# A change to a kernel

A Trainium2 kernel in Tile for eight cores. Each change is traced through the code before it is run; then its result is given, and at the end why.

## The inputs

From the reference program:

~~~python
kernel_name = 'mk_seq_postln_d1_jaxref_r4_b7ea01'
~~~

The reference program's inputs, by name, type and shape, before any split over the cores:

~~~text
L0_attn_x: bfloat16 [8, 1024, 256]
L0_attn_W_qkv: bfloat16 [16, 256, 48]
L0_attn_W_out: bfloat16 [16, 16, 256]
L0_ffn_mix_kernel: bfloat16 [3, 256]
L0_ffn_W1: bfloat16 [9, 256, 64]
L0_ffn_b1: bfloat16 [9, 64]
L0_ffn_W2: bfloat16 [9, 64, 256]
L0_ffn_b2: bfloat16 [9, 256]
L0_ffn_Wo1: bfloat16 [256, 64]
L0_ffn_bo1: bfloat16 [64]
L0_ffn_Wo2: bfloat16 [64, 9]
L0_ffn_bo2: bfloat16 [9]
L0_ffn_gamma: bfloat16 [256]
L0_ffn_beta: bfloat16 [256]
~~~

## The kernel

This version passes the check below.

~~~python
from contextlib import ExitStack
from concourse import mybir
F = mybir.dt.float32
BF = mybir.dt.bfloat16
FR = mybir.dt.float32r
I32 = mybir.dt.int32
AF = mybir.ActivationFunctionType
ALU = mybir.AluOpType
AX = mybir.AxisListType
ET = mybir.EngineType
S, D, NH, H, NP, DM = 1024, 256, 16, 16, 9, 64
CHUNKS = [(0, 25, [0, 1, 2]), (25, 24, [3, 4, 5]), (49, 15, [6, 7])]
LNBLK = [100, 128, 120]
EPS = 1e-5
NEG = -1e30
SAFE = 240.0
def input_shard_spec():
    return {"L0_attn_x": (("core_a", "core_b", "hbm"), None, None)}
def units_of_head():
    return [(kb, q) for kb in range(8) for q in range(2 * kb, 16)]
def runs_of(units):
    runs = []
    for i, (kb, q) in enumerate(units):
        if runs and runs[-1][1] == kb:
            runs[-1][3] += 1
        else:
            runs.append([i, kb, q, 1])
    return runs
def kernel(tc, ins, outs):
    nc = tc.nc
    with (
        tc.sbuf_pool(name="const", bufs=1) as cp,
        tc.sbuf_pool(name="work", bufs=2) as wp,
        tc.sbuf_pool(name="work4", bufs=4) as wq,
        tc.sbuf_pool(name="prob", bufs=5) as pp,
        ExitStack() as main,
    ):
        body(tc, nc, ins, outs[0], cp, wp, wq, pp, main)
def body(tc, nc, ins, out, cp, wp, wq, pp, main):
    x = ins["L0_attn_x"]
    mm = nc.tensor.matmul
    dve, pool, act = nc.vector, nc.gpsimd, nc.scalar
    ps = {}
    def misc(shape, dt=F):
        return ps["m"].tile(shape, dt, name="misc", tag="misc")
    x_sb = cp.tile([128, 8, D], BF, name="x_sb")
    xr = x[0].rearrange("(t p) d -> p t d", p=128)
    wraw = cp.tile([128, 2, 16, 48], BF, name="wraw")
    Wq = ins["L0_attn_W_qkv"]
    for i in range(2):
        nc.sync.dma_start(out=x_sb[:, 4 * i:4 * i + 4, :], in_=xr[:, 4 * i:4 * i + 4, :])
    for n0, n1 in ((0, 2), (2, 8)):
        for v in range(2):
            for dc in range(2):
                a, e = 8 * v + n0, 8 * v + n1
                nc.sync.dma_start(out=wraw[:, dc, a:e], in_=Wq[a:e, dc * 128:(dc + 1) * 128, :].rearrange("n p c -> p n c"))
    ld = nc.sync.dma_start
    w1b = cp.tile([128, 2, NP, DM], BF, name="w1b")
    wo1b = cp.tile([128, 2, DM], BF, name="wo1b")
    for v in range(2):
        ld(out=w1b[:, v], in_=ins["L0_ffn_W1"][:, v * 128:(v + 1) * 128, :].rearrange("n p m -> p n m"))
    ld(out=wo1b[:], in_=ins["L0_ffn_Wo1"].rearrange("(v p) m -> p v m", p=128))
    wo_sb = cp.tile([128, 2, D], BF, name="wo_sb")
    ld(out=wo_sb[:], in_=ins["L0_attn_W_out"].rearrange("n h d -> (n h) d").rearrange("(c p) d -> p c d", p=128))
    mkT = cp.tile([128, 2, 3], BF, name="mkT")
    for v in range(2):
        ld(out=mkT[:, v, :], in_=ins["L0_ffn_mix_kernel"][:, v * 128:(v + 1) * 128].rearrange("t p -> p t"))
    w2 = cp.tile([128, 5, D], BF, name="w2")
    w2f = ins["L0_ffn_W2"].rearrange("n m d -> (n m) d")
    ld(out=w2[:, 0:4, :], in_=w2f[0:512, :].rearrange("(i p) d -> p i d", p=128))
    ld(out=w2[0:64, 4, :], in_=w2f[512:576, :])
    ld(out=w2[64:73, 4, :], in_=ins["L0_ffn_b2"][:, :])
    b1b = cp.tile([128, 5], BF, name="b1b")
    b1f = ins["L0_ffn_b1"][:, :].flatten()
    ld(out=b1b[:, 0:4], in_=b1f[0:512].rearrange("(i p) -> p i", p=128))
    ld(out=b1b[0:64, 4:5], in_=b1f[512:576].unsqueeze(1))
    bo1b = cp.tile([64, 1], BF, name="bo1b")
    ld(out=bo1b[:], in_=ins["L0_ffn_bo1"][:].unsqueeze(1))
    wo2b = cp.tile([64, NP], BF, name="wo2b")
    ld(out=wo2b[:], in_=ins["L0_ffn_Wo2"][:, :])
    bo2b = cp.tile([1, NP], BF, name="bo2b")
    ld(out=bo2b[:], in_=ins["L0_ffn_bo2"][:].unsqueeze(0))
    gam = cp.tile([128, D], BF, name="gam")
    ld(out=gam[:], in_=ins["L0_ffn_gamma"][:].partition_broadcast(128))
    bet = cp.tile([1, D], BF, name="bet")
    ld(out=bet[:], in_=ins["L0_ffn_beta"][:].unsqueeze(0))
    warm = cp.tile([128, 512], BF, name="warm")
    dve.memset(warm[:], 0.0)
    idf = cp.tile([128, 128], F, name="idf")
    pool.memset(idf[:], 1.0)
    pool.affine_select(idf[:], idf[:], pattern=[[-1, 128]], compare_op=ALU.is_equal, fill=0.0, base=0, channel_multiplier=1)
    idb = cp.tile([128, 128], BF, name="idb")
    pool.memset(idb[:], 1.0)
    pool.affine_select(idb[:], idb[:], pattern=[[-1, 128]], compare_op=ALU.is_equal, fill=0.0, base=0, channel_multiplier=1)
    tiny = cp.tile([1, 2], F, name="tiny")
    act.activation(tiny[:], warm[0:1, 0:2], AF.Exp)
    head = tc.psum_pool(name="ps_head", bufs=6, reuse_waits="tile")
    ps["m"] = head.__enter__()
    warmp = tc.psum_pool(name="ps_warm", bufs=1, reuse_waits="tile")
    warmp_pool = warmp.__enter__()
    pw0 = warmp_pool.tile([128, 512], F, name="warmps")
    def keep_warm(n):
        for _ in range(n):
            mm(pw0[:], lhsT=warm[:, 0:128], rhs=warm[:], start=True, stop=True)
    keep_warm(4)
    idf4 = idf.rearrange("p (j c) -> p j c", c=32)
    mq = cp.tile([128, 1], F, name="mq")
    dve.tensor_reduce(mq[:], idf4[:, :, 0:16], axis=AX.XY, op=ALU.add)
    kone = cp.tile([128, 1], F, name="kone")
    dve.tensor_reduce(kone[:], idf4[:, :, 16:18], axis=AX.XY, op=ALU.add)
    blk = cp.tile([128, 4], BF, name="blk")
    with nc.allow_low_precision("sums of zeros and one 1"):
        dve.tensor_reduce(blk[:], idf4[:, :, :], axis=AX.X, op=ALU.add)
    negm = cp.tile([128, 128], BF, name="negm")
    pool.memset(negm[:], 0.0)
    pool.affine_select(negm[:], negm[:], pattern=[[-1, 128]], compare_op=ALU.is_ge, fill=NEG, base=0, channel_multiplier=1)
    e64 = cp.tile([128, 2, 32], BF, name="e64")
    with nc.allow_low_precision("sums of zeros and one 1"):
        dve.tensor_tensor(e64.rearrange("p h c -> p (h c)"), idb[:, 0:64], idb[:, 64:128], op=ALU.add)
    vs = cp.tile([128, 8, 16, 32], BF, name="vs")
    pool.memset(vs[:, :, :, 16:32].bitcast(F), 0.0)
    pool.memset(vs[:, :, :, 16:17], 1.0)
    sel = cp.tile([128, 2, 17], BF, name="sel")
    pool.memset(sel[:], 0.0)
    for j in range(4):
        pool.tensor_copy(sel[32 * j:32 * j + 17, j % 2, :], idb[32 * j:32 * j + 17, 32 * j:32 * j + 17])
    mdc = [cp.tile([128, 128], BF, name=f"mdc{i}") for i in range(len(CHUNKS))]
    def mask_step(ci):
        q0, w, _ = CHUNKS[ci]
        gx = wp.tile([128, 2, 2, 32], BF, name="gx", tag="gx")
        dve.memset(gx[:], 0.0)
        for h in range(2):
            dve.tensor_copy(gx[:, :, h, 0:w], idb[:, 64 * h + q0:64 * h + q0 + w].unsqueeze(1).to_broadcast([128, 2, w]))
        pm = misc([128, 128])
        mm(pm[:], lhsT=gx.rearrange("p u h c -> p (u h c)"), rhs=negm[:], start=True, stop=True)
        dve.tensor_copy(mdc[ci][:], pm[:])
    xT = cp.tile([128, 2, S], BF, name="xT")
    for hf in range(2):
        for v in range(2):
            pt = misc([128, 512], BF)
            for t in range(4):
                nc.tensor.transpose(pt[:, t * 128:(t + 1) * 128], x_sb[:, 4 * hf + t, v * 128:(v + 1) * 128], idb[:])
            (dve.tensor_copy, act.copy)[v](xT[:, v, hf * 512:(hf + 1) * 512], pt[:])
        keep_warm(2)
    wqk = cp.tile([128, 2, 4, 2, 4, 32], BF, name="wqk")
    def prep_w(eng, g):
        for c in range(2):
            for u in range(2):
                eng.tensor_copy(
                    wqk[:, :, g, c, 2 * u:2 * u + 2, :],
                    wraw.rearrange("p d (v g u) c -> p d g u v c", v=2, u=2)[:, :, g, u, :, 16 * c:16 * c + 32],
                )
    prep_w(dve, 0)
    qT = [cp.tile([128, S], BF, name=f"qT{g}") for g in range(4)]
    kT = [cp.tile([128, S], BF, name=f"kT{g}") for g in range(4)]
    qz = [[cp.tile([128, S], BF, name=f"qz{g}_{v}") for v in range(2)] for g in range(4)]
    mv2 = cp.tile([128, 2], F, name="mv2")
    for v in range(2):
        dve.tensor_reduce(mv2[:, v:v + 1], idf.rearrange("p (u v c) -> p v u c", v=2, c=32)[:, v], axis=AX.XY, op=ALU.add)
    def split_q(eng, g, h):
        for v in range(2):
            eng.tensor_scalar(qz[g][v][:, h], qT[g][:, h], mv2[:, v:v + 1], None, op0=ALU.mult)
    sq = [cp.tile([128, 2, S], BF, name=f"sq{i}") for i in range(2)]
    def proj(g, c, hf, p):
        for v in range(2):
            mm(p, lhsT=wqk[:, v, g, c].rearrange("p j c -> p (j c)"), rhs=xT[:, v, hf * 512:(hf + 1) * 512], start=(v == 0), stop=(v == 1))
    def evac_qk(g, c, hf, p):
        o = (qT, kT)[c][g][:, hf * 512:(hf + 1) * 512]
        if c == 0:
            act.activation(o, p, AF.Identity, scale=mq[:, 0:1])
        else:
            dve.tensor_scalar(o, p, mq[:, 0:1], kone[:, 0:1], op0=ALU.mult, op1=ALU.add)
    def norms(nrm, i0, i1, g):
        for i in range(i0, i1):
            mm(nrm[:, i, :], lhsT=sq[g % 2][:, i // 8, (i % 8) * 128:(i % 8 + 1) * 128], rhs=blk[:], start=True, stop=True)
    def square(g, hf):
        h = slice(hf * 512, (hf + 1) * 512)
        dve.tensor_tensor(sq[g % 2][:, 0, h], qT[g][:, h], qT[g][:, h], op=ALU.mult)
        dve.tensor_tensor(sq[g % 2][:, 1, h], kT[g][:, h], kT[g][:, h], op=ALU.mult)
    m1 = cp.tile([128, 4], F, name="m1")
    flags = [cp.tile([1, 1], I32, name=f"flag{i}") for i in range(2)]
    def set_max(g, nrm):
        dve.tensor_reduce(m1[:, g:g + 1], nrm.rearrange("p i j -> p (i j)"), axis=AX.X, op=ALU.max)
    def set_flag(i):
        pf = misc([2, 128])
        mm(pf[:], lhsT=m1[:, 2 * i:2 * i + 2], rhs=idf[:], start=True, stop=True)
        pf2 = wp.tile([2, 1], F, name="pf2", tag="pf2")
        dve.tensor_reduce(pf2[:], pf[:], axis=AX.X, op=ALU.max)
        pg = misc([1, 2])
        mm(pg[:], lhsT=pf2[:], rhs=idf[0:2, 0:2], start=True, stop=True)
        m2 = wp.tile([1, 1], F, name="m2", tag="m2")
        dve.tensor_reduce(m2[:], pg[:], axis=AX.X, op=ALU.max)
        dve.tensor_scalar(flags[i][:], m2[:], SAFE, None, op0=ALU.is_gt)
    def guard(i):
        rv = nc.values_load(flags[i][0:1, 0:1], engines={ET.PE, ET.DVE}, min_val=0, max_val=1,
                            skip_runtime_bounds_check_because="the result of a comparison, compared with 1 and not used as an address")
        with tc.If(rv == 1):
            for g in (2 * i, 2 * i + 1):
                mx = wp.tile([128, 8, 4], F, name="gmx", tag="gmx")
                mt = wp.tile([128, 1], F, name="gmt", tag="gmt")
                for j in range(4):
                    for qb in range(8):
                        n = 128 * qb + 128
                        for c in range(0, n, 512):
                            e = min(n, c + 512)
                            ps = misc([128, 512])
                            mm(ps[:, 0:e - c], lhsT=qT[g][32 * j:32 * j + 16, qb * 128:(qb + 1) * 128], rhs=kT[g][32 * j:32 * j + 16, c:e],
                               start=True, stop=True, tile_position=(32 * j, 0))
                            if e == n:
                                dve.tensor_tensor(ps[:, n - 128 - c:n - c], ps[:, n - 128 - c:n - c], negm[:], op=ALU.add)
                            dve.tensor_reduce(mx[:, qb, j:j + 1] if c == 0 else mt[:], ps[:, 0:e - c], axis=AX.X, op=ALU.max)
                            if c:
                                dve.tensor_tensor(mx[:, qb, j:j + 1], mx[:, qb, j:j + 1], mt[:], op=ALU.max)
                rr = wp.tile([128, 8, 4, 32], BF, name="grr", tag="grr")
                dve.memset(rr[:], 0.0)
                dve.tensor_scalar(rr[:, :, :, 16], mx[:], -1.0, None, op0=ALU.mult)
                dve.scalar_tensor_tensor(rr[:, :, :, 17], mx[:], -1.0, rr[:, :, :, 16], op0=ALU.mult, op1=ALU.subtract)
                for qb in range(8):
                    pt = misc([128, 128], BF)
                    nc.tensor.transpose(pt[:], rr[:, qb].rearrange("p j c -> p (j c)"), idb[:])
                    dve.tensor_tensor(qT[g][:, qb * 128:(qb + 1) * 128], qT[g][:, qb * 128:(qb + 1) * 128], pt[:], op=ALU.add)
                split_q(dve, g, slice(0, S))
    def proj_v(tt):
        p = misc([128, 2, 256])
        vps.append(p)
        for i in range(2):
            t = 2 * tt + i
            for v in range(2):
                mm(p[:, i, :], lhsT=xT[:, v, t * 128:(t + 1) * 128], rhs=wraw[:, v, :, 32:48], start=(v == 0), stop=(v == 1))
    def evac_v(t):
        (act.copy, dve.tensor_copy)[t // 2 % 2](
            vs[:, t, :, 0:16].rearrange("p (g u v) h -> p v (g u) h", u=2, v=2),
            vps[t // 2][:, t % 2].rearrange("p (v a h) -> p v a h", v=2, h=16),
        )
    vps = []
    prep_w(dve, 1)
    prep_w(pool, 2)
    prep_w(pool, 3)
    for g in range(2):
        for hf in range(2):
            h = slice(hf * 512, (hf + 1) * 512)
            for c in range(2):
                p = misc([128, 512])
                proj(g, c, hf, p[:])
                act.activation((qT, kT)[c][g][:, h], p[:], AF.Identity, scale=mq[:, 0:1], **(dict(bias=kone[:, 0:1]) if c else {}))
            square(g, hf)
            split_q(dve, g, h)
    nrm = warmp_pool.tile([128, 2, 16, 4], F, name="nrm")
    proj_v(0)
    norms(nrm[:, 0], 0, 16, 0)
    mask_step(0)
    proj_v(1)
    keep_warm(3)
    norms(nrm[:, 1], 0, 16, 1)
    dve.tensor_reduce(m1[:, 0:2], nrm.rearrange("p g i j -> p g (i j)"), axis=AX.X, op=ALU.max)
    proj_v(2)
    keep_warm(2)
    set_flag(0)
    for t in (0, 1, 2, 3):
        evac_v(t)
    proj_v(3)
    for t in (4, 5, 6, 7):
        evac_v(t)
    keep_warm(4)
    warmp.__exit__(None, None, None)
    head.__exit__(None, None, None)
    for k, nb in (("s", 2), ("b", 1), ("m", 3)):
        ps[k] = main.enter_context(tc.psum_pool(name=f"ps_{k}", bufs=nb, reuse_waits="tile"))
    guard(0)
    w1 = cp.tile([128, 2, NP * DM], FR, name="w1")
    pool.tensor_copy(w1[:], w1b.rearrange("p v n m -> p v (n m)"))
    wo1 = cp.tile([128, 2, DM], FR, name="wo1")
    pool.tensor_copy(wo1[:], wo1b[:])
    idr = cp.tile([128, 128], FR, name="idr")
    pool.tensor_copy(idr[:], idf[:])
    dg = cp.tile([128, 2, 3, 128], FR, name="dg")
    mkf = cp.tile([128, 2, 3], F, name="mkf")
    pool.tensor_copy(mkf[:], mkT[:])
    for v in range(2):
        for t in range(3):
            pool.tensor_scalar(dg[:, v, t, :], idf[:], mkf[:, v, t:t + 1], None, op0=ALU.mult)
    onesb = cp.tile([128, 2], BF, name="onesb")
    pool.memset(onesb[:], 1.0)
    oner = cp.tile([1, 128], BF, name="oner")
    pool.memset(oner[:], 1.0)
    onesf = cp.tile([1, 128], F, name="onesf")
    pool.memset(onesf[:], 1.0)
    half = cp.tile([128, 4], F, name="half")
    pool.memset(half[:], -0.5)
    cmean = cp.tile([128, 2], F, name="cmean")
    pool.memset(cmean[:], 1.0 / D)
    cmr = cp.tile([128, 2], FR, name="cmr")
    pool.tensor_copy(cmr[:], cmean[:])
    rank = cp.tile([128, 1, NP], F, name="rank")
    for i in range(NP):
        pool.memset(rank[:, 0, i:i + 1], float(NP - i))
    bo1 = cp.tile([64, 1], F, name="bo1")
    pool.tensor_copy(bo1[:], bo1b[:])
    wo2 = cp.tile([64, NP], F, name="wo2")
    pool.tensor_copy(wo2[:], wo2b[:])
    bo2 = cp.tile([1, NP], F, name="bo2")
    pool.tensor_copy(bo2[:], bo2b[:])
    x1 = cp.tile([128, 2, S + 2], FR, name="x1")
    zero2 = cp.tile([128, 2, 1], F, name="zero2")
    pool.memset(zero2[:], 0.0)
    pool.tensor_copy(x1[:, :, 0:1], zero2[:])
    pool.tensor_copy(x1[:, :, S + 1:S + 2], zero2[:])
    wmax = max(c[1] for c in CHUNKS)
    b2s = []
    for i in range(2):
        b2 = cp.tile([128, 4, wmax, 2, 16], BF, name=f"b2_{i}")
        pool.memset(b2.rearrange("p g q u a -> p (g q u a)").bitcast(F), 0.0)
        b2s.append(b2)
    hms = []
    for i in range(3):
        hm = cp.tile([128, 640], BF, name=f"hm{i}")
        pool.memset(hm[:, 576:640], 0.0)
        hms.append(hm)
    wsum = cp.tile([128, 2], F, name="wsum")
    b1f32 = cp.tile([128, 5], F, name="b1f32")
    pool.memset(b1f32[:], 0.0)
    pool.tensor_copy(b1f32[:, 0:4], b1b[:, 0:4])
    pool.tensor_copy(b1f32[0:64, 4:5], b1b[0:64, 4:5])
    b1s = cp.tile([128, 5, 16], BF, name="b1s")
    pool.memset(b1s[:], 0.0)
    for i in range(5):
        for k in range(2 if i < 4 else 1):
            pool.tensor_copy(b1s[64 * k:64 * k + 64, i, 2 * i + k:2 * i + k + 1], b1f32[64 * k:64 * k + 64, i:i + 1])
    UN = units_of_head()
    stream = []
    for ci, (q0, w, _) in enumerate(CHUNKS):
        cap = 512 // w // 2 * 2
        nt = -(-len(UN) // cap)
        U = -(-len(UN) // nt)
        U += U % 2
        tl = [UN[i:i + U] for i in range(0, len(UN), U)]
        for g in range(4):
            for i, units in enumerate(tl):
                for v in range(2):
                    stream.append(dict(ci=ci, g=g, v=v, units=units, runs=runs_of(units), first=(i == 0), last=(i == len(tl) - 1)))
    def emit_s(i):
        t = stream[i]
        q0, w, _ = CHUNKS[t["ci"]]
        g, v = t["g"], t["v"]
        s = ps["s"].tile([128, 2, 512], F, name="s", tag="s")
        first = True
        for pos, kb, qh, cnt in t["runs"]:
            for u in range(2):
                rows = slice(64 * u, 64 * u + 64)
                if qh == 2 * kb:
                    assert cnt >= 2
                    mm(
                        s[:, u, pos * w:(pos + 2) * w].rearrange("p (h c) -> p h c", c=w),
                        lhsT=mdc[t["ci"]][rows, :], rhs=e64[rows, :, 0:w],
                        start=first, stop=False, tile_position=(64 * u, 0), skip_group_check=True,
                    )
            for u in range(2):
                rows = slice(64 * u, 64 * u + 64)
                mm(
                    s[:, u, pos * w:(pos + cnt) * w],
                    lhsT=kT[g][rows, kb * 128:(kb + 1) * 128],
                    rhs=qz[g][v][rows, :].rearrange("p (a b) -> p a b", b=64)[:, qh:qh + cnt, q0:q0 + w],
                    start=(first and qh != 2 * kb), stop=True, tile_position=(64 * u, 0), skip_group_check=True,
                )
            first = False
        t["s"] = s
    def emit_e(i):
        t = stream[i]
        n = len(t["units"]) * CHUNKS[t["ci"]][1]
        p = pp.tile([128, 2, 512], BF, name="p", tag="p")
        act.activation(p[:, :, 0:n], t["s"][:, :, 0:n], AF.Exp, scale=0.25)
        t["p"] = p
    cur = {}
    def emit_av(i):
        a, b_ = stream[i], stream[i + 1]
        ci, g = a["ci"], a["g"]
        q0, w, _ = CHUNKS[ci]
        if a["first"]:
            cur["b"] = ps["b"].tile([128, 512], F, name="b", tag="b")
        b = cur["b"]
        runs = a["runs"]
        mms = [(vs, kb, qh, pos, cnt) for pos, kb, qh, cnt in runs]
        for r, (vt, kb, qh, pos, cnt) in enumerate(mms):
            for t in (a, b_):
                for u in range(2):
                    j = 2 * u + t["v"]
                    mm(
                        b[32 * j:32 * j + 32, qh * w:(qh + cnt) * w],
                        lhsT=vt[:, kb, 4 * g + j, :],
                        rhs=t["p"][:, u, pos * w:(pos + cnt) * w],
                        start=(a["first"] and r == 0), stop=(a["last"] and r == len(mms) - 1),
                        tile_position=(0, 32 * j), skip_group_check=True,
                    )
        cur["open"] = (b, 16 * w) if not a["last"] else None
        if a["last"]:
            b2 = b2s[ci % 2]
            view = b[:, 0:16 * w].rearrange("p (a b) -> p b a", b=w)
            if ci == len(CHUNKS) - 1:
                dve.tensor_copy(b2[0:64, g, 0:w, 0, :], view[0:64])
                dve.tensor_copy(b2[64:128, g, 0:w, 1, :], view[64:128])
            else:
                bb = wp.tile([128, wmax, 16], BF, name="bb", tag="bb")
                dve.tensor_copy(bb[:, 0:w, :], view)
                for u in range(2):
                    pool.tensor_copy(b2[64 * u:64 * u + 64, g, 0:w, u, :], bb[64 * u:64 * u + 64, 0:w, :])
    def post_steps(ci):
        q0, w, _ = CHUNKS[ci]
        n = 16 * w
        tok0 = 16 * q0
        b2 = b2s[ci % 2]
        L = LNBLK[ci]
        T = n // L
        st = {}
        def c_step(a, e):
            if a == 0:
                st["y"] = wp.tile([128, 2, n], FR, name="y", tag="y")
                st["yt"] = wp.tile([128, 2, n], F, name="yt", tag="yt")
            c = misc([128, e - a, 2, 17])
            for q in range(a, e):
                for g in range(4):
                    mm(c[32 * g:32 * g + 32, q - a], lhsT=b2[:, g, q].rearrange("p u a -> p (u a)"), rhs=sel[:], start=True, stop=True, tile_position=(0, 32 * g))
            r = wp.tile([128, 13, 2], F, name="r", tag="r")
            dve.reciprocal(r[:, 0:e - a, :], c[:, :, :, 16])
            dve.tensor_tensor(r[:, 0:e - a, :], r[:, 0:e - a, :], wsum[:].unsqueeze(1).to_broadcast([128, e - a, 2]), op=ALU.mult)
            dve.tensor_tensor(
                st["yt"][:, :, a * 16:e * 16].rearrange("p v (q h) -> p q v h", h=16),
                c[:, :, :, 0:16], r[:, 0:e - a, :].unsqueeze(3).to_broadcast([128, e - a, 2, 16]), op=ALU.mult)
        def y_step():
            y, yt = st["y"], st["yt"]
            ysq = wp.tile([128, 2, n], FR, name="ysq", tag="ysq")
            dve.tensor_tensor(y[:], yt[:], xT[:, :, tok0:tok0 + n], op=ALU.add)
            if over:
                act.activation(ysq[:], y[:], AF.Square)
            else:
                pool.tensor_tensor(ysq[:, 0], y[:, 0], y[:, 0], op=ALU.mult)
                dve.tensor_tensor(ysq[:, 1], y[:, 1], y[:, 1], op=ALU.mult)
            st["ysq"] = ysq
        def stat_step():
            ps = misc([128, T, 2, 2])
            for i in range(T):
                for k, src in enumerate((st["y"], st["ysq"])):
                    for v in range(2):
                        mm(ps[0:L, i, k, :], lhsT=src[:, v, i * L:(i + 1) * L], rhs=cmr[:], start=(v == 0), stop=(v == 1))
            mean = wp.tile([128, T], F, name="mean", tag="mean")
            dve.tensor_copy(mean[0:L], ps[0:L, :, 0, 0])
            var = wp.tile([128, T], F, name="var", tag="var")
            dve.tensor_tensor(var[0:L], mean[0:L], mean[0:L], op=ALU.mult)
            dve.scalar_tensor_tensor(var[0:L], ps[0:L, :, 1, 0], EPS, var[0:L], op0=ALU.add, op1=ALU.subtract)
            rr = wp.tile([128, 2, T], FR, name="rr", tag="rr")
            rs = wp.tile([128, T], F, name="rs", tag="rs")
            pool.tensor_tensor(rs[0:L], var[0:L], half[0:L, 0:T], op=ALU.pow)
            st["mean"], st["rs"], st["rr"] = mean, rs, rr
        def rr_step():
            rr, rs = st["rr"], st["rs"]
            dve.tensor_copy(rr[0:L, 0, :], rs[0:L])
            dve.scalar_tensor_tensor(rr[0:L, 1, :], st["mean"][0:L], -1.0, rs[0:L], op0=ALU.mult, op1=ALU.mult)
        def bc_step(k):
            bc = misc([128, n])
            for i in range(T):
                mm(bc[:, i * L:(i + 1) * L], lhsT=st["rr"][0:L, k, i:i + 1].to_broadcast([L, 128]), rhs=idr[0:L, 0:L], start=True, stop=True)
            if k == 0:
                dve.tensor_tensor(st["yt"][:], st["y"][:], bc[:].unsqueeze(1).to_broadcast([128, 2, n]), op=ALU.mult)
            else:
                dve.tensor_tensor(x1[:, :, 1 + tok0:1 + tok0 + n], st["yt"][:], bc[:].unsqueeze(1).to_broadcast([128, 2, n]), op=ALU.add)
        m = -(-w // (-(-w // 13)))
        steps = [(1, lambda a=a: c_step(a, min(a + m, w))) for a in range(0, w, m)]
        steps[0] = (0.75 + 0.007 * n, steps[0][1])
        return steps + [(0.8, y_step), (1.3 + 0.006 * n, stat_step), (2.4, rr_step), (0.4, lambda: bc_step(0)), (0.6, lambda: bc_step(1))]
    def ffn_steps(ci):
        tl = CHUNKS[ci][2]
        T = len(tl)
        W = 128 * T
        s0 = 128 * tl[0]
        st = {}
        def conv_step(v):
            if v == 0:
                st["xm"] = wp.tile([128, 2, W], FR, name="xm", tag="xm")
            xm = st["xm"]
            pc = misc([128, W])
            for t in range(3):
                mm(pc[:], lhsT=dg[:, v, t, :], rhs=x1[:, v, s0 + t:s0 + t + W], start=(t == 0), stop=(t == 2))
            (act.copy if over and v else dve.tensor_copy)(xm[:, v, :], pc[:])
        def o_step():
            po = misc([64, W])
            for v in range(2):
                mm(po[:], lhsT=wo1[:, v], rhs=st["xm"][:, v, :], start=(v == 0), stop=(v == 1))
            th = wp.tile([64, W], F, name="th", tag="th")
            act.activation(th[:], po[:], AF.Tanh, bias=bo1[:, 0:1])
            st["th"] = th
        def score_step():
            sc = misc([128, T, NP])
            for t in range(T):
                mm(sc[:, t, :], lhsT=st["th"][:, t * 128:(t + 1) * 128], rhs=wo2[:], start=True, stop=False)
                mm(sc[:, t, :], lhsT=onesf[:], rhs=bo2[:], start=False, stop=True)
            mx = wp.tile([128, T], F, name="mx", tag="mx")
            dve.tensor_reduce(mx[:], sc[:], axis=AX.X, op=ALU.max)
            eq = wp.tile([128, T, NP], F, name="eq", tag="eq")
            dve.tensor_tensor(eq[:], sc[:], mx[:].unsqueeze(2).to_broadcast([128, T, NP]), op=ALU.is_equal)
            dve.tensor_tensor(eq[:], eq[:], rank[:].to_broadcast([128, T, NP]), op=ALU.mult)
            dve.tensor_reduce(mx[:], eq[:], axis=AX.X, op=ALU.max)
            oh = wp.tile([128, T, NP], BF, name="oh", tag="oh")
            dve.tensor_tensor(oh[:], eq[:], mx[:].unsqueeze(2).to_broadcast([128, T, NP]), op=ALU.is_equal)
            st["oh"] = oh
            st["ob16"] = wp.tile([128, T, D], BF, name="ob16", tag="ob16")
        def h_step(t):
            oh = st["oh"]
            hm = hms[tl[t] % 3]
            pa = misc([128, 8, DM])
            for v in range(2):
                mm(pa.rearrange("p n m -> p (n m)"), lhsT=st["xm"][:, v, t * 128:(t + 1) * 128], rhs=w1[:, v, 0:512], start=(v == 0), stop=(v == 1))
            pool.tensor_copy(hm[:, 576:585], oh[:, t, :])
            dve.tensor_tensor(hm[:, 0:512].rearrange("p (n m) -> p n m", m=DM), pa[:], oh[:, t, 0:8].unsqueeze(2).to_broadcast([128, 8, DM]), op=ALU.mult)
            pb = misc([128, DM])
            for v in range(2):
                mm(pb[:], lhsT=st["xm"][:, v, t * 128:(t + 1) * 128], rhs=w1[:, v, 512:576], start=(v == 0), stop=(v == 1))
            dve.tensor_tensor(hm[:, 512:576], pb[:], oh[:, t, 8:9].to_broadcast([128, DM]), op=ALU.mult)
        def ht_step(t):
            hm = hms[tl[t] % 3]
            pt = misc([128, 5, 128], BF)
            for i in range(5):
                nc.tensor.transpose(pt[:, i, :], hm[:, i * 128:(i + 1) * 128], idb[:])
            ht = wq.tile([128, 5, 128], BF, name="ht", tag="ht")
            (act.copy if over else dve.tensor_copy)(ht[:], pt[:])
            st["ht", t] = ht
        def xt_step(t):
            px = misc([128, D])
            mm(px[:], lhsT=oner[:], rhs=bet[:], start=True, stop=False, skip_group_check=True)
            for v in range(2):
                mm(px[:, v * 128:(v + 1) * 128], lhsT=x1[:, v, 1 + s0 + t * 128:1 + s0 + (t + 1) * 128], rhs=idr[:], start=False, stop=(v == 1), skip_group_check=True)
            xtb = wq.tile([128, D], F, name="xtb", tag="xtb")
            (act.copy if over else dve.tensor_copy)(xtb[:], px[:])
            st["xtb", t] = xtb
        def z_step(t):
            z = misc([128, D])
            ht = st["ht", t]
            for v in range(2):
                mm(z[:, v * 128:(v + 1) * 128], lhsT=x1[:, v, 1 + s0 + t * 128:1 + s0 + (t + 1) * 128], rhs=idr[:], start=(v == 0), stop=False, skip_group_check=True)
            for i in range(5):
                kk = 128 if i < 4 else 73
                mm(z[:], lhsT=ht[0:kk, i, :], rhs=w2[0:kk, i, :], start=False, stop=(i == 4), skip_group_check=True)
            f = wq.tile([128, D], F, name="f", tag="f")
            bs = wq.tile([128, 6], F, name="bs", tag="bs")
            mv = wq.tile([128, 2], F, name="mv", tag="mv")
            rs = wq.tile([128, 1], F, name="rs2", tag="rs2")
            dve.bn_stats(bs[:], z[:])
            dve.bn_aggr(mv[:], bs[:])
            dve.tensor_scalar(rs[:], mv[:, 1:2], EPS, None, op0=ALU.add)
            pool.tensor_tensor(rs[:], rs[:], half[:, 0:1], op=ALU.pow)
            dve.scalar_tensor_tensor(f[:], z[:], mv[:, 0:1], gam[:], op0=ALU.subtract, op1=ALU.mult)
            st["f", t], st["rs2", t] = f, rs
        def f_step(t):
            f = st["f", t]
            dve.scalar_tensor_tensor(f[:], f[:], st["rs2", t][:, 0:1], st["xtb", t][:], op0=ALU.mult, op1=ALU.add)
            bs = wq.tile([128, 6], F, name="bs3", tag="bs3")
            mv = wq.tile([128, 2], F, name="mv3", tag="mv3")
            rs = wq.tile([128, 1], F, name="rs3", tag="rs3")
            dve.bn_stats(bs[:], f[:])
            dve.bn_aggr(mv[:], bs[:])
            dve.tensor_scalar(rs[:], mv[:, 1:2], EPS, None, op0=ALU.add)
            pool.tensor_tensor(rs[:], rs[:], half[:, 0:1], op=ALU.pow)
            st["mv3", t], st["rs3", t] = mv, rs
        def o16_step(t):
            dve.tensor_scalar(st["ob16"][:, t, :], st["f", t][:], st["mv3", t][:, 0:1], st["rs3", t][:, 0:1], op0=ALU.subtract, op1=ALU.mult)
        def send_step():
            ob16 = st["ob16"]
            ev = cp.tile([128, 8, T, D], BF, name=f"every{ci}")
            with tc.collective(replica_groups=[list(range(8))], shared_outs=[ev[:]], sems=1) as cc:
                (recv,) = cc.sems
                inc = cc.remote_dma_broadcast_einops(ev[:], ob16[:], remote_sem=recv, repeat="R p t f -> S p R t f")
                cc.wait_inc(recv, inc, acquire=[ev[:]])
            for t in range(T):
                nc.sync.dma_start(
                    out=out[:, s0 + 128 * t:s0 + 128 * (t + 1), :].rearrange("r p d -> p r d"),
                    in_=ev[:, :, t, :],
                )
        left = [T]
        def done():
            left[0] -= 1
            if not left[0]:
                send_step()
        def spawn():
            score_step()
            for t in range(T):
                chains.append([now + 1.8 + 1.5 * t, [(0, lambda t=t: h_step(t)), (0.5, lambda t=t: xt_step(t)), (1.1, lambda t=t: ht_step(t)), (1.2, lambda t=t: z_step(t)),
                                                 (2.2, lambda t=t: f_step(t)), (2.2, lambda t=t: o16_step(t)), (0, done)]])
        steps = [(1.8, lambda: conv_step(0)), (0.7, lambda: conv_step(1)), (1.2, o_step)]
        return steps + [(1.8, spawn)]
    def wsum_step():
        pw = misc([128, 4])
        for v in range(2):
            for c in range(2):
                mm(pw[:, 2 * v:2 * v + 2], lhsT=wo_sb[:, c, v * 128:(v + 1) * 128], rhs=onesb[:], start=(c == 0), stop=(c == 1))
        dve.tensor_copy(wsum[:], pw.rearrange("p (v t) -> p v t", t=2)[:, :, 0])
    def b2_step():
        pb = misc([128, D])
        for i in range(5):
            kk = 128 if i < 4 else 64
            mm(pb[64:73, :], lhsT=b1s[0:kk, i, 0:9], rhs=w2[0:kk, i, :], start=(i == 0), stop=(i == 4), tile_position=(0, 64))
        dve.tensor_tensor(w2[64:73, 4, :], pb[64:73, :], w2[64:73, 4, :], op=ALU.add)
    N = len(stream)
    chains = []
    over = False
    def proj_chain(g):
        st = {}
        def pj(hf, c):
            p = misc([128, 512])
            proj(g, c, hf, p[:])
            dve.tensor_scalar(((qT, kT)[c])[g][:, hf * 512:(hf + 1) * 512], p[:], mq[:, 0:1], kone[:, 0:1] if c else None, op0=ALU.mult, **(dict(op1=ALU.add) if c else {}))
            if c:
                square(g, hf)
            else:
                split_q(dve, g, slice(hf * 512, (hf + 1) * 512))
        def nr(a):
            if a == 0:
                st["n"] = misc([128, 16, 4])
            norms(st["n"], a, a + 8, g)
            if a:
                set_max(g, st["n"])
        return [(0.8, lambda hf=hf, c=c: pj(hf, c)) for hf in range(2) for c in range(2)] + [(1.6, lambda: nr(0)), (0, lambda: nr(8))]
    def dummy(n):
        pd = misc([128, 512])
        for _ in range(n):
            mm(pd[:], lhsT=warm[:, 0:128], rhs=warm[:], start=True, stop=True)
    def fillers(most):
        k = 0
        for ch in list(chains):
            while ch[1] and ch[0] <= now and k < most:
                f = ch[1].pop(0)[1]
                f()
                k += 1
                if ch[1]:
                    ch[0] = now + ch[1][0][0]
            if not ch[1]:
                chains.remove(ch)
        return k
    g2 = next(i for i in range(N) if stream[i]["g"] == 2)
    chains.append([0, proj_chain(2) + proj_chain(3) + [(1.0, lambda: set_flag(1))]])
    chains.append([14.0, [(0, wsum_step), (1.5, b2_step)] + [(1.5, lambda ci=ci: mask_step(ci)) for ci in range(1, len(CHUNKS))]])
    now = 0.0
    emit_s(0)
    emit_s(1)
    dummy(4)
    for t in range(N):
        now += 0.06 + 1.667e-3 * len(stream[t]["units"]) * CHUNKS[stream[t]["ci"]][1]
        emit_e(t)
        if t + 2 < N:
            if t + 2 == g2:
                guard(1)
                dummy(2)
            emit_s(t + 2)
        if t % 2 == 1:
            emit_av(t - 1)
            if stream[t]["last"] and stream[t]["g"] == 3:
                ci = stream[t]["ci"]
                steps = post_steps(ci) + ffn_steps(ci)
                chains.append([now + steps[0][0], steps])
        if not fillers(2) and t % 2 == 1:
            dummy(1)
    over = True
    while chains:
        now += 0.5
        fillers(99)
~~~

## The check

Each version is built for the chip and then run in the instruction-level simulator with its race detector on. The run must end, and the outputs must be finite and agree with the reference within bounds. A version can fail by a data race, a semaphore race, a deadlock, NaN or inf, wrong values, a read of memory that it has not written, or a refusal by the build. The simulator fills memory that was never written with NaN and refuses most reads of bytes that still belong to an earlier tile. Tile gives a tile its slot at its first write; tiles of one tag take their slots in the order in which the code first writes them, while other ready work may be reordered; a deadlock over slots is found when the kernel is built.

## Change 1, to the kernel above

~~~diff
--- before.py
+++ after.py
@@ -476,6 +476,14 @@
             if v == 0:
                 st["xm"] = wp.tile([128, 2, W], FR, name="xm", tag="xm")
             xm = st["xm"]
+            if not over:
+                ca = wp.tile([128, W], F, name="ca", tag="ca")
+                cb = wp.tile([128, W], F, name="cb", tag="cb")
+                pool.tensor_scalar(ca[:], x1[:, v, s0:s0 + W], mkf[:, v, 0:1], None, op0=ALU.mult)
+                for t in (1, 2):
+                    pool.tensor_scalar(cb[:], x1[:, v, s0 + t:s0 + t + W], mkf[:, v, t:t + 1], None, op0=ALU.mult)
+                    pool.tensor_tensor(xm[:, v, :] if t == 2 else ca[:], ca[:], cb[:], op=ALU.add)
+                return
             pc = misc([128, W])
             for t in range(3):
                 mm(pc[:], lhsT=dg[:, v, t, :], rhs=x1[:, v, s0 + t:s0 + t + W], start=(t == 0), stop=(t == 2))
@@ -583,7 +591,7 @@
             for t in range(T):
                 chains.append([now + 1.8 + 1.5 * t, [(0, lambda t=t: h_step(t)), (0.5, lambda t=t: xt_step(t)), (1.1, lambda t=t: ht_step(t)), (1.2, lambda t=t: z_step(t)),
                                                  (2.2, lambda t=t: f_step(t)), (2.2, lambda t=t: o16_step(t)), (0, done)]])
-        steps = [(1.8, lambda: conv_step(0)), (0.7, lambda: conv_step(1)), (1.2, o_step)]
+        steps = [(1.8, lambda: conv_step(0)), (0.7, lambda: conv_step(1)), (1.2 if over else 6.5, o_step)]
         return steps + [(1.8, spawn)]
     def wsum_step():
         pw = misc([128, 4])
@@ -654,7 +662,7 @@
                 ci = stream[t]["ci"]
                 steps = post_steps(ci) + ffn_steps(ci)
                 chains.append([now + steps[0][0], steps])
-        if not fillers(2) and t % 2 == 1:
+        if t % 2 == 1 and not fillers(4):
             dummy(1)
     over = True
     while chains:
~~~

### Trace

1. Hunks in order.
   - `conv_step`: while `over` is false, new work tags `ca` and `cb` ([128, W] fp32) and Pool products and sums into `xm`, then `return`; no `misc` bank is taken.
   - `ffn_steps`: the delay before `o_step` becomes 6.5 while `over` is false.
   - Main loop: `if not fillers(2) and t % 2 == 1` becomes `if t % 2 == 1 and not fillers(4)`. This touches the issue time of every chain, `proj_chain(2)`, `proj_chain(3)` and `set_flag(1)` among them.

2. Operands of the Pool conv. `x1`, `mkf`, `ca`, `cb` and `xm` are all SBUF, so the Trainium skill's PSUM page, which bars GpSimd from PSUM, is not touched. For chunk 0, W = 384. Tap t reads `x1[:, v, s0 + t:s0 + t + W]`, at most column 2+384 = 386. For the last chunk s0 = 768, W = 256, and the end is 768+2+256 = 1026 = S+2, inside the tile. `mkf` is written by `pool.tensor_copy(mkf[:], mkT[:])` before the stream starts. Sums: tap 0 goes to `ca`, tap 1 is added into `ca`, tap 2 into `xm[:, v, :]`. All three taps are present and `xm` is filled for both v. In-place `ca` is element for element, and Tile supplies the waits.

3. Does space hold? Per-partition bytes, 32-byte padding:
   - const 142880 (with `every` 32768, `qz` 16384, `b2` 12800);
   - work 19552 × 2 = 39104;
   - work4 3520 × 4 = 14080;
   - prob 10240.
   
   The sum is 206304. The new tags add 1536 × 2 × 2 = 6144, giving 212448. The Trainium skill's SBUF page gives about 208 KiB usable, 212992 bytes. It fits, with 544 spare, though that limit is stated only approximately.

4. Does the `over` test behave? `over` is a local of `body` read at call time. `ffn_steps` is called only inside the loop, so its delay is 6.5 always. A conv run in the drain takes the old matmul path, complete in itself; `o_step` follows both convs in the same list, so the values agree.

5. Main loop. `fillers` is now called only for odd t, because `t % 2 == 1` is tested first. The bound of 4 rarely matters: after a step, `ch[0] = now + ch[1][0][0]`, so a chain advances past one step in a call only when the next delay is 0.

6. Which consumers depend on issue by a fixed t? `guard(1)` is issued when `t + 2 == g2`. For chunk 0: w = 25, cap = 20, 72 units, nt = 4, U = 18, four lists, two v, so 8 stream entries per g and g2 = 16. `guard(1)` therefore comes at t = 14, before any filler call of that trip. Each trip adds 0.06 + 0.001667 × 450 = 0.810.

7. The old schedule as a control: pj at t = 0, 1, 2, 3; nr(0) and nr(8) at t = 5 (4.861 against 4.841); pj at 6, 7, 8, 9; nr at 11; `set_flag(1)`, due at 10.72, at t = 13 (11.34). It lands one trip before `guard(1)`.

8. The new schedule.
   - t = 1, 3, 5, 7: the four pj of g = 2.
   - nr(0) is due at 6.481 + 1.6 = 8.081; t = 9 has now = 8.10, so nr(0) and nr(8) run.
   - t = 11 runs pj(hf 0, c 0) of g = 3, and t = 13 runs pj(hf 0, c 1).
   
   At t = 14 the chain still holds two pj, both nr and `set_flag(1)`.

9. What `guard(1)` reads then: `nc.values_load(flags[1][0:1, 0:1], ...)`. The only writer of `flags[1]` is `dve.tensor_scalar(flags[i][:], m2[:], SAFE, ...)` in `set_flag(1)`, issued later in program order. Tile orders a later write after an earlier read, not before it. So the load reads bytes that nothing has written. The If body also names the second half of `qT[3]` and `kT[3]`, unwritten too. This is independent of engine timing.

10. Remaining places. `emit_s(16)` reads `kT[2]` and `qz[2]`, complete by t = 7. For g = 3, entry 24 is issued at t = 22; the last pj of g = 3 falls at t = 17, in time. `mask_step(1)` falls at t = 21, before entry 32 at t = 30. Neither adds a fault.

11. Weighing. The early `guard(1)` is fixed by the Python schedule and met on every run: a read of the never-written `flags[1]`. The narrow space total is a lesser risk of a build refusal. The forecast is a read of unwritten memory.

Verdict before the run: it reads memory that it has not written, or goes out of bounds (chance of passing: 4 in 100).

### Result

The version read memory that it had not written, or went out of bounds.

~~~text
concourse.bass_interp.WorkerFailure: Worker process crashed during simulation: 1 (exit code 1), 2 (exit code 1), 3 (exit code 1), 4 (exit code 1), 5 (exit code 1), 6 (exit code 1), 7 (exit code 1), 8 (exit code 1)
Worker 1 raised RuntimeError: Attempt to read data for sbuf tensor flag1_248 (id: 56) accessed memory that's uninitialized
(The other workers' errors are in this exception's `raised`, and on stderr.)
~~~

## Trying a fix

Step 9 found it: flag1_248 in the message is `flags[1]`, read by `guard(1)` at t = 14 before `set_flag(1)` is issued, as step 8 counts. A repair must serve the fillers on every trip until that guard; later trips can keep the change's odd-only rule.

~~~diff
--- before.py
+++ after.py
@@ -663,5 +663,5 @@
                 steps = post_steps(ci) + ffn_steps(ci)
                 chains.append([now + steps[0][0], steps])
-        if t % 2 == 1 and not fillers(4):
+        if (t % 2 == 1 or t + 2 < g2) and not fillers(4) and t % 2 == 1:
             dummy(1)
     over = True
~~~

Through t = 13 every trip calls `fillers`, so `set_flag(1)` is issued at t = 13 (11.34 against 10.72), one trip before the guard. Later, `wsum_step` falls at t = 17 and the second and third masks at t = 21 and 23, before entries 32 and 64. Chunk 0's Pool conv now runs for the first time, a small numeric risk in the expert choice. The space total is unchanged, and that build reached simulation. Chance of passing: 87 in 100.

The patched version passed the check.

The run confirms the cure: the flag is written before it is read, and the values pass; it was not run on a chip. The Pool convolution, the 6.5 delay and the bound of 4 stay; the even trips 0 to 12 lose the odd-only rule. No hunk was tested alone. "A repair must serve the fillers on every trip until that guard" is too strong: issuing the remaining steps just before `guard(1)` also puts the writer first.

## Why change 1 failed

Tile tracks dependencies in traced order, so a load traced before its only writer waits for nothing. Before the change, `fillers(2)` stood first in its condition and ran on every trip; that call rate alone kept `set_flag(1)` ahead of `guard(1)`.

A chip could be harmed too: the branch would test stale SBUF bytes. Under If, the guard would read `qT[3]` and `kT[3]` before all of them are written, and later projections would overwrite the second half of the `qT[3]` it had adjusted; otherwise a needed guard could be skipped. That follows from the code's order; no chip run shows it.

The trace in hindsight. The forecast before the first run was right. Steps 6 to 9 decided it, and their times recount: 0.06 + 0.001667 × 450 = 0.810; nr(0) is due at 8.08 and reached at t = 9.

Step 10 recounts too: the last pj of g = 3 falls at t = 17. `wsum_step`, due at 14.0, runs at t = 17 (14.58), `b2_step` at 19 (16.2) and `mask_step(1)` at 21 (17.8).

Step 3's constant total was given with only three of its terms; the tiles of `const` do recount to 142880. The build went through, settling that space doubt. The patched version keeps the Pool convolution and passes, which bears out step 2 for chunk 0, the only chunk whose `conv_step` runs while `over` is false; the other two convolve in the drain, by matmul.

To carry over. When a change makes the routine that issues queued steps run less often, recount by hand which step has been issued when each fixed-trip consumer, such as a flag load, is traced: a writer traced later gives the read no dependency.
